# A change to a kernel

A Trainium2 kernel in raw Bass. Each change is traced through the code before it is run; then its result is given, and at the end why.

## The inputs

From the reference program:

~~~python
kernel_name = 'mk_seq_postln_d1_jaxref_r4_6ea376'
~~~

The reference program's inputs, by name, type and shape:

~~~text
L0_attn_x: float32 [1, 4096, 256]
L0_attn_Wqkv_w: float32 [256, 256]
L0_attn_Wqkv_b: float32 [256]
L0_attn_U: float32 [16, 32]
L0_attn_Wo_w: float32 [256, 256]
L0_ffn_w1_w: float32 [1024, 256]
L0_ffn_w1_s: float32 [1024]
L0_ffn_w2_w: float32 [1024, 256]
L0_ffn_w2_s: float32 [1024]
L0_ffn_h1_w: float32 [1024, 1024]
L0_ffn_h1_s: float32 [1024]
L0_ffn_h2_w: float32 [1024, 1024]
L0_ffn_h2_s: float32 [1024]
L0_ffn_w3_w: float32 [256, 1024]
L0_ffn_w3_s: float32 [256]
~~~

## The kernel

This version passes the check below. Parts that the changes do not touch are left out, as marked.

~~~python
import itertools
from contextlib import ExitStack
import numpy as np
import concourse.bass as bass
from concourse import mybir
F32, F32R, BF16, I32 = mybir.dt.float32, mybir.dt.float32r, mybir.dt.bfloat16, mybir.dt.int32
ALU = mybir.AluOpType
ACT = mybir.ActivationFunctionType
AX = mybir.AxisListType
P = 128
N, D, H = 4096, 256, 16
DK = D // H
HALF = DK // 2
NT = N // P
QW = 512
NQ = N // QW
TQ = QW // P
HT = NT // H
KT = N // P
DC = D // P
# ... lines 21 to 25 left out
KQ = 8
KEYS = KQ * P
QPB = KT // KQ
PAIRS = 2 * KT
NB_ALL = NQ * NBLK
SLOTS = 3
RING = 6
ROUND = 1.5 * 2.0 ** 23
EPS = 1e-5
YS = 2
XB, FB = 3, 4
WCHUNKS = (2 * DC * HID + 2 * HC * HID + HC * D) // QW
# ... lines 38 to 63 stand in the diff
           25: ((22, 1), (24, 0), (30, 3))}
LATE_BLOCKS = range(8, NB_ALL - 1)
LATE = [KT * _b + _u for _b in LATE_BLOCKS for _u in LATE_AT]
LATE_NUMBER = {_u: _k for _k, _u in enumerate(LATE)}
PLACES = {}
for _b in LATE_BLOCKS:
    for _u, _at in LATE_AT.items():
        for _what, (_v, _place) in zip((0, 1, "sums"), _at):
            PLACES.setdefault((KT * _b + _v, _place), []).append((_what, KT * _b + _u))
ACT_PAIRS = [(_u, _s) for _u in range(NB_ALL * KT) for _s in range(1 if _u in LATE_NUMBER else 2)]
# ... lines 74 to 86 left out
class Steps:
    def __init__(self, eng, sem, base=0):
        self.eng, self.sem, self.base, self.n = eng, sem, base, 0
    def did(self, ins):
        ins.then_inc(self.sem, 1)
        self.n += 1
    def settle(self):
        self.eng.wait_ge(self.sem, self.base + self.n)
def postln_block(nc, a, out):
    ctx = ExitStack()
    with ctx:
        def sb(name, shape, dt):
            return ctx.enter_context(nc.sbuf_tensor(name, shape, dt))
        def sem(name):
            return ctx.enter_context(nc.semaphore(name))
        KSD = nc.dram_tensor("KSD", (H, 2 * DK + 1, N), F32).ap()
        QSD = nc.dram_tensor("QSD", (H, 2 * DK + 2, N), F32).ap()
        ident = sb("ident", [P, P], F32)
        identb = sb("identb", [P, P], BF16)
        sgn = sb("sgn", [P, 2, DC, D], BF16)
        alpha = sb("alpha", [P, 2, D], F32)
# ... lines 108 to 112 left out
        sm = sb("sm", [P, 8, H], F32)
# ... lines 114 to 116 left out
        yq = sb("yq", [P, TQ, D], F32)
        same = sb("same", [P, QW], F32)
        flag = sb("flag", [1, 2], I32)
        epsc = sb("epsc", [P, 1], F32)
# ... lines 121 to 140 left out
        with ExitStack() as life:
# ... lines 142 to 145 left out
            PB, KSL, QSL, V17, accS, Y, LS, rl, first_y, first_x = scope(
                ("PB", [P, RING, 2 * QW], F32),
                ("KSL", [P, 2, 2, KEYS], F32R),
                ("QSL", [P, 2, 2, QW], F32R),
                ("V17", [P, NT, H, DK + 1], F32),
                ("accS", [P, QW], F32),
                ("Y", [P, YS, H, DK], F32),
                ("LS", [P, NB_ALL, H], F32),
                ("rl", [P, H], F32),
                ("first_y", [P, TQ * D], F32),
                ("first_x", [P, TQ, D], F32))
            mlp[True] = mlp_memory(True, weights)
            first_x1T = mlp[True][9]
            first_qb = first_y[:, 0:TQ * D // 2].bitcast(BF16).rearrange("p (i d) -> p i d", d=D)
# ... lines 160 to 166 stand in the diff
            ("rq", [P, TQ, H, DK], F32), ("rk", [P, TQ, H, DK], F32), ("rkT", [P, 2, QW], F32),
            ("sqq", [P, 2, QW], F32R), ("sqk", [P, 2, QW], F32R),
# ... lines 169 to 188 stand in the diff
        setup_full, setup_read = sem("setup_full"), sem("setup_read")
        q_high, k_high, q_abs, k_abs = sem("q_high"), sem("k_high"), sem("q_abs"), sem("k_abs")
        consts_ready, dve_s = sem("consts_ready"), sem("dve_s")
        q_first, consts_first = sem("q_first"), [sem(f"consts_first{k}") for k in range(2)]
        k_first = [sem(f"k_first{k}") for k in range(2)]
        q_out, k_out = [sem(f"q_out{g}") for g in range(NQ)], [sem(f"k_out{g}") for g in range(NQ)]
# ... lines 195 to 210 left out
        def wait_alone(eng, *waits):
            waits = [(sem, value if isinstance(value, int) else eng.to_reg(value)) for sem, value in waits]
            eng.wait_ge(consts_in, 16)
            for sem, value in waits:
                eng.wait_ge(sem, value)
        first, again = attempt("first", 3 * DK + 1), attempt("again", 3 * DK + 2)
# ... lines 217 to 288 left out
        def attend_act(act, at, n0, blocks, one):
            for pair in range(2 * blocks * KT):
                act.wait_ge(at["scores_ready"], n0 * PAIRS + (pair + 1 + one))
                if pair >= RING or one:
                    act.wait_ge(at["probs_free"], n0 * KT + (max(0, (pair - RING) // 2 + 1) + one))
# ... lines 294 to 296 left out
        def attend_dve(v, at, n0, blocks, one):
            sums = accS[:, :].rearrange("p (b f) -> p b f", f=VW)
            for b in range(blocks):
                s = Steps(v, at["dve_step"], n0 * 2 + (2 * b + 2 * one))
                v.wait_ge(at["probs_free"], n0 * KT + (b * KT + KT + one))
                if b > 0 or one:
                    v.wait_ge(at["y_ready"], n0 + (b + one))
                v.transpose(accS[:, :], ACC).then_inc(at["acc_saved"], 1)
# ... lines 305 to 310 left out
                v.tensor_tensor(Y[:, b % YS, :, :], sums[:, :, 0:DK], rl[:, :].unsqueeze(2).to_broadcast([P, H, DK]),
                                ALU.mult).then_inc(at["y_ready"], 1)
        y_rows = a["y"].rearrange("(n r) (q c) -> n (r q) c", n=NB_ALL, c=H * DK)
        def load_keys(sp, at, q, hb, rows=(0, 1)):
            k = q % QPB
            ks = KSD.rearrange("(s e) r k -> e r s k", e=2)
            for e in rows:
                for r0, r1, to in ((0, 2 * DK, 0), (DK, 2 * DK, 2 * DK)):
                    sp.dma_start(KSL[64 * e + to:64 * e + to + r1 - r0, q % 2, :, :].bitcast(F32),
                                 ks[e, r0:r1, 2 * hb:2 * hb + 2, k * KEYS:(k + 1) * KEYS]).then_inc(at["k_in"][q % 2], 16)
        def load_consts(sp, q, hb, came):
            ks = KSD.rearrange("(s e) r k -> e r s k", e=2)
            for e in range(2):
                sp.dma_start(KSL[64 * e + 3 * DK:64 * e + 3 * DK + 1, q % 2, :, :].bitcast(F32),
                             ks[e, 2 * DK:2 * DK + 1, 2 * hb:2 * hb + 2, 0:KEYS]).then_inc(came, 16)
        def load_queries(sp, at, b, hb, j, came=None):
            qs = QSD.rearrange("(s e) r k -> e r s k", e=2)
            for e in range(2):
                for r0, r1, to in ((0, DK, 0), (0, at["rows"] - DK, DK)):
                    sp.dma_start(QSL[64 * e + to:64 * e + to + r1 - r0, b % 2, :, :].bitcast(F32),
                                 qs[e, r0:r1, 2 * hb:2 * hb + 2, bass.ds(j * QW, QW)]).then_inc(came or at["q_in"][b % 2], 16)
        def attend_sp(sp, at, n0, j0, blocks, one):
# ... lines 333 to 344 left out
            for q in range(blocks * QPB):
                if q >= 2:
                    sp_wait(at["scores_ready"], n0 * PAIRS + ((q - 1) * 2 * KQ + one))
                load_keys(sp, at, q, q // QPB % NBLK)
                b = q // QPB
                if q % QPB == 1:
                    if b > 0:
                        spill(b - 1)
                    if b + 1 < blocks:
                        load_queries(sp, at, b + 1, (b + 1) % NBLK, j0 + (b + 1) // NBLK)
# ... lines 355 to 367 stand in the diff
                for k in range(TQ):
                    for c in range(DC):
                        ins = pe.transpose(turned[:, k * DC + c, :], qb[:, k, c * P:(c + 1) * P], identb[:, :])
            elif what == PR:
                pe.wait_ge(qT_saved, g + 1)
                for k in range(2):
                    for c in range(DC):
                        ins = pe.matmul(bank[:, k * D:(k + 1) * D], qTb[:, (2 * i + k) * DC + c, :], sgn[:, 0, c, :],
                                        start=c == 0, stop=c == DC - 1)
            elif what in (KT_, QT_):
                src, ready = (rk, rk_ready) if what == KT_ else (rq, rq_ready)
                pe.wait_ge(ready, 2 * g + 2)
                for k in range(TQ):
                    ins = pe.transpose(bank[:, k * P:(k + 1) * P], src[:, k, 8 * i:8 * i + 8, :].rearrange("p a f -> p (a f)"),
# ... lines 382 to 388 stand in the diff
                for half in range(2):
                    ins = pe.matmul(bank[0:H, :], nbk[:, half, :], src[:, half, :], start=half == 0, stop=half == 1)
            elif what == KM:
# ... lines 392 to 397 stand in the diff
                    eng.wait_ge(k_first[k], 64)
# ... lines 399 to 405 stand in the diff
            use = USE[what, i, g]
            bank = PS[:, bank_number[use], :]
            if what in (XT, KT_, KG, QT_):
                act.wait_ge(setup_full, use + 1)
                if what == XT:
                    if g:
                        act.wait_ge(setup_full, USE[PR, 1, g - 1] + 1)
                    act.copy(qTb[:, :, :].rearrange("p a b -> p (a b)"), bank.bitcast(BF16)).then_inc(qT_saved, 1)
                elif what == KT_:
                    if g:
# ... lines 416 to 430 stand in the diff
                    act.wait_ge(setup_full, USE[QN, 0, g - 1] + 1)
                act.activation(sqq[:, :, :], qhl[:, 0, :, :].bitcast(F32), ACT.Abs).then_inc(q_abs, 1)
        def quantise(v, s, g):
            m = mx[:, g % 2, :, :]
            src = xg[:, g % 2, :, :]
            v.wait_ge(x_in[g % 2], 16 * (g // 2) + 16)
            s.did(v.tensor_reduce(m[:, 0, :], src, AX.X, ALU.max, apply_absolute_value=True))
            s.settle()
            maxima(v, s, m)
            for i in range(TQ):
                ins = v.tensor_scalar(xq[:, i, :], src[:, i, :], m[:, 1, i:i + 1], 7.0, ALU.mult, ALU.mult)
            ins.then_inc(x_used, 1)
            v.wait_ge(x_used, g + 1)
            if g:
                v.wait_ge(setup_full, USE[XT, 0, g - 1] + 1)
            v.tensor_scalar(qb[:, :, :], xq[:, :, :], ROUND, -ROUND, ALU.add, ALU.add).then_inc(q_ready, 1)
            v.wait_ge(q_ready, g + 1)
        def rotate_queries(v, s, g):
# ... lines 449 to 457 left out
            if g:
                v.wait_ge(setup_full, USE[QT_, 1, g - 1] + 1)
            v.tensor_tensor(rq[:, :, :, 0:HALF], t[0], t[1], ALU.subtract).then_inc(rq_ready, 1)
            v.tensor_tensor(rq[:, :, :, HALF:DK], t[2], t[3], ALU.add).then_inc(rq_ready, 1)
        def keys_of(x):
            return x.rearrange("p i c f -> p (i c) f").rearrange("p (h k) f -> p h k f", h=TQ // HT)
        def rotate_keys(v, s, g):
# ... lines 465 to 472 left out
            for k, (x, y) in enumerate(((even, cos), (odd, sin), (even, sin), (odd, cos))):
                s.did(v.tensor_tensor(t[k], x, y, ALU.mult))
            s.settle()
            if g:
                v.wait_ge(setup_full, USE[KT_, 1, g - 1] + 1)
            v.tensor_tensor(rkv[:, :, :, 0:HALF], t[0], t[1], ALU.subtract).then_inc(rk_ready, 1)
            v.tensor_tensor(rkv[:, :, :, HALF:DK], t[2], t[3], ALU.add).then_inc(rk_ready, 1)
        def setup_dve(v, s, what, i, g):
            use = USE[what, i, g]
            bank = PS[:, bank_number[use], :]
            before = use < len(BEFORE)
            if what == XT:
                if before:
                    v.wait_ge(qT_saved, g + 1)
                    v.nop().then_inc(setup_read, 1)
                else:
                    v.wait_ge(setup_full, use + 1)
                    if g:
                        v.wait_ge(setup_full, USE[PR, 1, g - 1] + 1)
                    v.tensor_copy(qTb[:, :, :].rearrange("p a b -> p (a b)"), bank.bitcast(BF16)).then_inc(qT_saved, 1)
                    v.wait_ge(qT_saved, g + 1)
                    v.nop().then_inc(setup_read, 1)
            elif what == PR:
                m = mx[:, g % 2, :, :]
                v.wait_ge(setup_full, use + 1)
                for k in range(2):
                    ins = v.scalar_tensor_tensor(xq[:, 2 * i + k, :], bank[:, k * D:(k + 1) * D],
                                                 m[:, 2, 2 * i + k:2 * i + k + 1], alpha[:, 0, :], ALU.mult, ALU.mult)
                ins.then_inc(setup_read, 1)
                if i == 1:
                    v.wait_ge(setup_read, use + 1)
                    v.tensor_tensor(V17[:, g * TQ:(g + 1) * TQ, :, 0:DK], xq[:, :, :].rearrange("p i (c f) -> p i c f", f=DK),
                                    bias[:, :].rearrange("p (c f) -> p c f", f=DK).unsqueeze(1).to_broadcast([P, TQ, H, DK]),
                                    ALU.add).then_inc(proj_saved, 1)
                    v.wait_ge(proj_saved, g + 1)
            elif what == KT_:
                if before:
                    v.wait_ge(rk_saved, 2 * g + i + 1)
                    v.nop().then_inc(setup_read, 1)
                else:
                    v.wait_ge(setup_full, use + 1)
                    v.tensor_copy(rkT[:, i, :], bank).then_inc(rk_saved, 1)
# ... lines 515 to 535 stand in the diff
                    v.wait_ge(q_out[g - 1], 80)
                v.tensor_copy(sqr[:, :], bank[0:H, :]).then_inc(setup_read, 1)
            elif what == KN:
                v.wait_ge(setup_full, use + 1)
                v.tensor_reduce(kmp[:, 2 * g:2 * g + 2], bank[0:H, :].rearrange("p (u k) -> p u k", u=2), AX.X,
                                ALU.max).then_inc(setup_read, 1)
            elif what == KM:
                v.wait_ge(setup_full, use + 1)
                v.tensor_reduce(kmp[:, H:H + 1], bank[0:H, 0:H], AX.X, ALU.max).then_inc(setup_read, 1)
                v.wait_ge(setup_read, use + 1)
# ... lines 546 to 554 stand in the diff
                    rotate_queries(v, s, n)
        def store_keys(eng, g, p, halves=(0, 1)):
# ... lines 557 to 585 stand in the diff
                             sqr[:, :].bitcast(F32)).then_inc(q_out[g], 16)
            if what == KM:
                b = g // 2
                if b == 0:
                    return
                sp.wait_ge(consts_ready, b + 1)
                store_consts(sp, b)
        def store_consts(eng, b):
            eng.dma_start(KSD[BL * b:BL * b + BL, 2 * DK:2 * DK + 1, 0:KEYS].rearrange("h a k -> (h a) k"),
                          kcr[BL * b:BL * b + BL, :].bitcast(F32)).then_inc(consts_out[b], 16)
        x_rows = a["x"].rearrange("(t p) d -> p t d", p=P)
        def load_x(sp, g):
            sp.dma_start(xg[:, g % 2, :, :], x_rows[:, g * TQ:(g + 1) * TQ, :]).then_inc(x_in[g % 2], 16)
# ... lines 599 to 615 left out
        def late_scores_pe(pe, at, unit, e):
# ... lines 617 to 620 left out
            if n == 0 and e == 0:
                pe.wait_ge(setup_read, len(USE))
# ... lines 623 to 643 left out
        def first_pe(pe, at):
# ... lines 645 to 650 left out
            pe.wait_ge(setup_read, len(BEFORE))
# ... lines 652 to 656 left out
            for unit in range(NB_ALL * KT):
# ... lines 658 to 671 left out
                if n == FIRST_W:
                    pe.wait_ge(fx1T_split, 2)
                    pe.wait_ge(least_weight, 1)
                    pe.transpose(MISC[0:1, 0:P], sm[:, 5, 1:2], ident[:, :]).then_inc(weights_T, 1)
                place(unit, 2)
                if unit % KT == 0:
                    pe.wait_ge(at["acc_saved"], unit // KT + 1)
# ... lines 679 to 698 left out
        def exponentials_dve(v, s, unit):
            k = LATE_NUMBER[unit]
            for e in range(2):
                v.wait_ge(poly_scores, 2 * k + e + 1)
                v.tensor_scalar(ey[:, e * QW:(e + 1) * QW], MISC, LOG2E, -126.0, ALU.mult, ALU.max).then_inc(poly_read, 1)
# ... lines 704 to 718 left out
            v.scalar_tensor_tensor(late_dve[k % 2], ey, POW2[0], et, ALU.add, ALU.mult).then_inc(poly_ready, 1)
            v.wait_ge(poly_ready, k + 1)
        def check_dve(v, s, n):
# ... lines 722 to 729 left out
            v.nop().then_inc(weights_checked, 1)
# ... lines 731 to 1028 left out
        def feed_sp(sp, exact):
# ... lines 1030 to 1035 left out
            def load_x(g):
                k = g % XB * TQ
                for s in range(4):
                    sp.dma_start(xb[s * VW:(s + 1) * VW, k:k + TQ, :], x_v[g, s]).then_inc(x_back, 16)
# ... lines 1040 to 1060 left out
        def feed_pe(pe, exact):
# ... lines 1062 to 1098 left out
            def layer23(g, l, between):
                for o in range(HC):
                    if o >= 4:
                        pe.wait_ge(read[l], g * HC + o - 3)
                    bank = o + 5 if l == 2 else 7 + o // 2
# ... lines 1104 to 1152 left out
        def feed_act(act, exact):
            _, _, _, SL, hf, _, _, _, hidden, x1p = mlp[exact]
            x1_whole = SL[:, :, :] if exact else x1p[:, 0, :, :]
            def sqrt(call, slots):
                act.wait_ge(var_ready, call)
                act.activation(rs[:, 0, slots[0]:slots[-1] + 1, :], mv[:, slots[0]:slots[-1] + 1, :, 1], ACT.Sqrt,
                               bias=epsc[:, :]).then_inc(std_ready, 1)
# ... lines 1160 to 1186 left out
            if exact:
                for done in (yT_saved, std_ready, x1T_saved):
                    act.nop().then_inc(done, 1)
# ... lines 1190 to 1198 left out
        def feed_dve(v, exact):
            xb, yb, qb2, SL, hf, _, _, _, hidden, x1p = mlp[exact]
            def split(sf, whole, parts, ready):
                sf.did(v.tensor_copy(parts[0], whole))
                sf.settle()
                v.tensor_tensor(parts[1], whole, parts[0], ALU.subtract).then_inc(ready, 1)
# ... lines 1205 to 1211 left out
            def part_y(sf, g):
# ... lines 1213 to 1221 left out
                v.tensor_scalar(qb2[:, :, :], yq[:, :, :], ROUND, -ROUND, ALU.add, ALU.add).then_inc(y_ready, 1)
# ... lines 1223 to 1257 left out
            def gate(sf, g):
                for o in range(HC):
                    v.wait_ge(silu_saved, g * HC + o + 1)
                    v.scalar_tensor_tensor(hf[:, o % FB, :] if exact else hidden[0][:, 0, o, :], PS[:, 2 * (o % 2) + 1, :], s12[:, 1, o:o + 1],
                                           SL[:, o % 2, :], ALU.mult, ALU.mult).then_inc((l_read if exact else l_saved)[0], 1)
# ... lines 1263 to 1265 left out
            def residual(sf, g):
                xg = xb[:, bass.ds(g % XB * TQ, TQ), :]
                v.wait_ge(l_ready[3], g + 1)
                v.tensor_tensor(yq[:, :, :], out_bank, s3[:, :].unsqueeze(1).to_broadcast([P, TQ, D]),
                                ALU.mult).then_inc(l_saved[3], 1)
# ... lines 1271 to 1291 left out
            if exact:
                for done in (y_ready, var_ready, x1_ready, x1_split):
                    v.nop().then_inc(done, 1)
# ... lines 1295 to 1301 left out
            with v.Fori(1, NQ - 1) as g:
                k = body(g, True, False, (g - 1) * K + n)
                assert k == K, k
            n += (NQ - 2) * K
            n += body(NQ - 1, False, False, n)
            norms(Steps(v, dve_f, n), NQ + 2, None, NQ - 1)
        def first_keys(eng, e):
# ... lines 1309 to 1328 stand in the diff
                    sp.wait_ge(first["y_out"][k], 16 * (NB_ALL // 2))
                sp.wait_ge(attended, 1)
                feed_sp(sp, exact)
            def again_sp(sp):
                for k in range(2):
                    sp.wait_ge(first["y_out"][k], 16 * (NB_ALL // 2))
                maxima_sp(sp)
                sp.wait_ge(again["dve_step"], 2)
                with sp.Fori(0, NQ) as j:
                    attend_sp(sp, again, j * NBLK, j, NBLK, 1)
                for k in range(2):
                    sp.wait_ge(again["y_out"][k], 16 * (NB_ALL // 2) + 1)
                first_chunk_sp(sp)
            then_mlp(sp, mlp_sp, again_sp)
# ... lines 1343 to 1348 stand in the diff
            for q in range(2):
                for h in range(BL):
                    s, e = divmod(h, 2)
                    pool.dma_start(KSL[64 * e + 3 * DK:64 * e + 3 * DK + 1, q, s, :].bitcast(F32),
                                   kcr[h:h + 1, :].bitcast(F32)).then_inc(consts_first[q], 16)
            store_consts(pool, 0)
            pool.wait_ge(setup_read, len(USE))
            pool.wait_ge(q_out[NQ - 1], 80)
            pool.wait_ge(k_out[NQ - 1], 128)
            pool.wait_ge(consts_out[NBLK - 1], 16)
            for n in range(WCHUNKS):
                pool.wait_ge(first["probs_free"], IN_RING[CHECK_UNITS[n]] - PIECES + 1)
                if n >= PIECES:
                    pool.wait_ge(weights_checked, n - PIECES + 1)
                pool.dma_start(weight_piece(True, n)[0], a["mlp"][:, n * QW:(n + 1) * QW]).then_inc(wc_in[n % PIECES], 16)
            pool.wait_ge(late_free, len(LATE))
            unit = KT * (NB_ALL - 1)
            for n in range(WCHUNKS):
                piece, ready = weight_piece(True, n)
                if ready is w_in[True][2]:
                    unit += 1
                    pool.wait_ge(first["probs_free"], IN_RING[unit])
                    pool.dma_start(piece, a["mlp"][:, n * QW:(n + 1) * QW]).then_inc(ready, 16)
            def mlp_pool(pool, exact):
                pool.wait_ge(attended, 1)
                feed_pool(pool, exact)
            then_mlp(pool, mlp_pool, lambda pool: None)
# ... lines 1376 to 1400 stand in the diff
            def again_pe(pe):
                maxima_pe(pe)
                pe.nop().then_inc(again["scores_ready"], 1)
                pe.nop().then_inc(again["probs_free"], 1)
                with pe.Fori(0, NQ) as j:
                    attend_pe(pe, again, j * NBLK, NBLK, 1)
                first_chunk_again_pe(pe)
            pe.wait_ge(sums_checked, 1)
            pe.transpose(MISC[0:1, 0:P], sm[:, 5, 0:1], ident[:, :]).then_inc(sums_T, 1)
            then_mlp(pe, feed_pe, again_pe)
        @block.scalar
        def _(act):
            for dst, src in ((ident[:, :], a["ident"]), (gblk[:, :], a["mask"]), (UTt[:, :], a["UT"])):
                act.dma_start(dst, src).then_inc(consts_in, 16)
            for dst, src in ((bias[:, :], a["bias"]), (rotk[:, :, :], a["rotk"]), (rotq[:, :, :, :], a["rotq"]),
                             (s3[:, :], a["s3"]), (s12[:, :, :], a["s12"])):
# ... lines 1417 to 1426 stand in the diff
                with act.Fori(0, NQ) as j:
                    attend_act(act, again, j * NBLK, NBLK, 1)
            then_mlp(act, feed_act, again_act)
        @block.vector
        def _(v):
            s = Steps(v, dve_p)
# ... lines 1433 to 1476 stand in the diff
            first_dve(v, s, first)
            v.wait_ge(sums_T, 1)
            v.tensor_reduce(sm[0:1, 6, 0:1], MISC[0:1, 0:P], AX.X, ALU.min).then_inc(sums_checked, 1)
            v.wait_ge(sums_checked, 2)
            v.tensor_scalar(flag[:, 0:1], sm[0:1, 6, 0:1], -1.0, 1.0, ALU.mult, ALU.add).then_inc(flag_ready, 1)
            def mlp_dve(v, exact):
                v.nop().then_inc(attended, 1)
                feed_dve(v, exact)
            def again_dve(v):
# ... lines 1486 to 1489 left out
                v.memset(ACC, 0.0).then_inc(again["acc_saved"], 2)
                v.nop().then_inc(again["y_ready"], 1)
                for k in range(YS):
                    v.nop().then_inc(again["y_out"][k], 1)
# ... lines 1494 to 1497 left out
def kernel(**inputs):
# ... lines 1499 to 1507 left out
    rq = rot_tables(p[:, None] + P * np.arange(NT)[None, :])
    rk = rot_tables(H * (p[:, None, None] + P * np.arange(HT)[None, :, None]) + np.arange(H)[None, None, :])
    def rows(w, n):
# ... lines 1511 to 1538 left out
~~~

## The check

Each version is built for the chip and then run in the instruction-level simulator with its race detector on. The run must end, and the outputs must be finite and agree with the reference within bounds. A version can fail by a data race, a semaphore race, a deadlock, NaN or inf, wrong values, a read of memory that it has not written, or a refusal by the build. The simulator fills memory that was never written with NaN and refuses most reads of bytes that still belong to an earlier tile.

## Change 1, to the kernel above

~~~diff
--- before.py
+++ after.py
@@ -38,26 +38,26 @@
 SUM_LOW, SUM_HIGH = 1e-26, 1e37
 SHIFT = 0.04
 WPIECES = [2 * DC * HID // QW, HC * HID // QW, HC * HID // QW, HC * D // QW]
-XT, PR, KT_, KG, KN, KM, QT_, QN = "XT", "PR", "KT", "KG", "KN", "KM", "QT", "QN"
-BEFORE = [(XT, 0, 0), (PR, 0, 0), (PR, 1, 0), (KT_, 0, 0), (KT_, 1, 0), (XT, 0, 1), (KG, 0, 0), (KG, 1, 0),
-          (QT_, 0, 0), (QT_, 1, 0), (PR, 0, 1), (PR, 1, 1), (KN, 0, 0), (QN, 0, 0), (KT_, 0, 1), (KT_, 1, 1),
-          (KG, 0, 1), (KG, 1, 1), (KN, 0, 1), (KM, 0, 1), (XT, 0, 2), (PR, 0, 2), (PR, 1, 2)]
+XT, PR, KT_, KG, KN, KM, QT_, QN, WS, WT = "XT", "PR", "KT", "KG", "KN", "KM", "QT", "QN", "WS", "WT"
+BEFORE = [(XT, 0, 0), (PR, 0, 0), (PR, 1, 0), (XT, 0, 1), (PR, 0, 1), (PR, 1, 1), (KT_, 0, 0), (KT_, 1, 0), (KG, 0, 0),
+          (KG, 1, 0), (KN, 0, 0), (QT_, 0, 0), (QT_, 1, 0), (QN, 0, 0), (KT_, 0, 1), (KT_, 1, 1), (KG, 0, 1), (KG, 1, 1),
+          (KN, 0, 1), (KM, 0, 1)]
 VISITS = ((XT, 0, 2), (PR, 0, 4), (PR, 1, 6), (QT_, 0, 12), (QT_, 1, 14), (QN, 0, 17), (KT_, 0, 19), (KT_, 1, 21),
           (KG, 0, 24), (KG, 1, 26), (KN, 0, 29), (KM, 0, 33))
-SETUP_AT = {3: (QT_, 0, 1), 5: (QT_, 1, 1), 8: (QN, 0, 1)}
+SETUP_AT = {3: (QT_, 0, 1), 5: (QT_, 1, 1), 8: (QN, 0, 1), 11: (WS, 0, 0), 16: (WT, 0, 0)}
 for _g in range(2, NQ):
     for _what, _i, _u in VISITS:
         if (_what, _i, _g) not in BEFORE and (_what != KM or _g % 2):
             assert _u + KT * (_g - 2) not in SETUP_AT
             SETUP_AT[_u + KT * (_g - 2)] = (_what, _i, _g)
-AFTER = {(PR, 1, 0): [("keys", 0), ("quantise", 1), ("queries", 0)], (PR, 1, 1): [("keys", 1)],
-         (QN, 0, 0): [("quantise", 2)], (PR, 1, 2): [("queries", 1)], (QT_, 1, 1): [("queries", 2)]}
+AFTER = {(PR, 1, 0): [("keys", 0)], (PR, 1, 1): [("queries", 0)], (KT_, 1, 0): [("keys", 1)],
+         (KM, 0, 1): [("quantise", 2), ("queries", 1)]}
 for _g in range(2, NQ):
     AFTER[QT_, 1, _g] = [("keys", _g)]
-    if _g > 2:
-        AFTER[PR, 1, _g] = [("queries", _g)]
+    AFTER[PR, 1, _g] = [("queries", _g)]
     if _g < NQ - 1:
         AFTER[KG, 1, _g] = [("quantise", _g + 1)]
+AFTER[QN, 0, 1] = [("means", 0)]
 USE = {_v: _k for _k, _v in enumerate(BEFORE + [SETUP_AT[_u] for _u in sorted(SETUP_AT)])}
 assert len(USE) == len(BEFORE) + len(SETUP_AT)
 LATE_AT = {1: ((0, 1), (2, 1), (11, 3)), 11: ((5, 1), (9, 1), (19, 1)), 14: ((12, 3), (17, 1), (26, 0)),
@@ -160,7 +160,7 @@
             MK, MQ, mrow = scope(("MK", [P, N], F32R), ("MQ", [P, N], F32R), ("mrow", [P, 2, P], F32R))
         with ExitStack() as life:
             mlp[False] = mlp_memory(False, weight_tiles(life, False))
-        (TD, TP, xg, xq, qb, rq, rk, rkT, sqq, sqk, qhl, khl, sqr, kcr, rotq, rotk, bias, UTt, gblk, ones, nbk,
+        (TD, TP, xg, xq, qb, rq, rk, rkT, sqq, sqk, qhl, khl, sqr, kcr, rotq, rotk, bias, UTt, gblk, gblk_1, ones, nbk,
          kmp) = scope(
             ("TD", [P, 4 * QW], F32), ("TP", [P, 4 * QW], F32),
             ("xg", [P, 2, TQ, D], F32), ("xq", [P, TQ, D], F32), ("qb", [P, TQ, D], BF16),
@@ -169,20 +169,26 @@
             ("qhl", [P, 2, 2, QW], F32R), ("khl", [P, 2, 2, QW], F32R),
             ("sqr", [H, QW], F32R), ("kcr", [H, KEYS], F32R),
             ("rotq", [P, 2, NT, HALF], F32), ("rotk", [P, 2, HT * H * HALF], F32), ("bias", [P, D], F32),
-            ("UTt", [2 * DK, P], F32), ("gblk", [P, P], F32), ("ones", [P, KEYS], F32),
+            ("UTt", [2 * DK, P], F32), ("gblk", [P, P], F32), ("gblk_1", [P, P], F32), ("ones", [P, KEYS], F32),
             ("nbk", [P, 2, H], F32R), ("kmp", [H, 4 * H], F32))
         PS = ctx.enter_context(nc.psum_tensor("PS", [P, 8, QW], F32))
         ACC, MISC = PS[:, 6, :], PS[:, 7, :]
         MISCB = MISC.bitcast(BF16).rearrange("p (a b) -> p a b", b=P)
         SGNB = PS[:, 4, :].bitcast(BF16).rearrange("p (a b) -> p a b", b=P)
-        W = TD[:, 0:1024].rearrange("p (w c d) -> p w c d", w=2, d=D)
-        WA = TD[:, 1024:2048].rearrange("p (w c d) -> p w c d", w=2, d=D)
-        WB = TP[:, 0:1024].rearrange("p (w c d) -> p w c d", w=2, d=D)
-        WSG = TP[:, 1024:1536].bitcast(BF16).rearrange("p (w c d) -> p w c d", w=2, d=D)
+        flat = yq[:, :, :].rearrange("p i d -> p (i d)")
+        W = [w.rearrange("p (c d) -> p c d", d=D) for w in (TD[:, 0:512], flat[:, 0:512])]
+        WA = [w.rearrange("p (c d) -> p c d", d=D) for w in (TD[:, 512:1024], flat[:, 512:1024])]
+        WB = [w.rearrange("p (c d) -> p c d", d=D) for w in (TP[:, 0:512], same[:, :])]
+        WSG = [w.bitcast(BF16).rearrange("p (c d) -> p c d", d=D) for w in (TP[:, 512:768], accS[:, 0:256])]
+        khl_1 = [w.bitcast(F32R).rearrange("p (i k) -> p i k", k=QW) for w in (
+            first_y[:, :], first_x[:, :, :].rearrange("p i d -> p (i d)"))]
+        khl_0 = [khl[:, p, :, :] for p in range(2)]
+        qhl_0 = [qhl[:, p, :, :] for p in range(2)]
         wc = [yq[:, :, :].rearrange("p i d -> p (i d)")[:, k * QW:(k + 1) * QW] for k in range(2)]
         wc16 = [qTb[:, 4 * k:4 * k + 4, :].rearrange("p a b -> p (a b)") for k in range(2)]
-        consts_in, tables_in, weights_in, x_in = sem("consts_in"), sem("tables_in"), sem("weights_in"), [sem(f"x_in{k}") for k in range(2)]
-        dve_set, pe_set = sem("dve_set"), sem("pe_set")
+        consts_in, tables_in, weights_in, x_in = (sem("consts_in"), sem("tables_in"), [sem(f"weights_in{k}") for k in range(2)],
+                                                  [sem(f"x_in{k}") for k in range(2)])
+        dve_set, pe_set, pool_set, dve_o = sem("dve_set"), sem("pe_set"), sem("pool_set"), sem("dve_o")
         dve_p, dve_c = sem("dve_p"), sem("dve_c")
         x_used, q_ready, proj_saved, qT_saved = sem("x_used"), sem("q_ready"), sem("proj_saved"), sem("qT_saved")
         rq_ready, rk_ready, rk_saved = sem("rq_ready"), sem("rk_ready"), sem("rk_saved")
@@ -355,13 +361,50 @@
             spill(blocks - 1)
         BANKS = (7, 0, 1, 2, 3, 4, 5)
         bank_number = {use: BANKS[use % len(BANKS)] if use < len(BEFORE) else 7 for use in USE.values()}
+        O_MEANS, O_SIGNS = 4, 11
+        S_MEANS, S_SIGNS = 4, 10
         bank_before = {use: max([k for k in range(use) if bank_number[k] == bank_number[use]], default=-1)
                        for use in USE.values()}
+        def means_pe(pe, k, total, rows):
+            pe.matmul(total, ones[:, 0:P], sm[:, 0, k * DC:(k + 1) * DC], start=True, stop=True)
+            for c in range(DC):
+                ins = pe.matmul(rows[:, c * P:(c + 1) * P], ones[:, 0:P], accS[:, c * P:(c + 1) * P], start=True, stop=True)
+            return ins
+        def signs_pe(pe, k, turned):
+            for c in range(DC):
+                for r in range(DC):
+                    ins = pe.transpose(turned[:, c * 2 + r, :], WSG[k][:, r, c * P:(c + 1) * P], identb[:, :])
+            return ins
+        def sums_dve(v, s, k):
+            v.wait_ge(weights_in[k], 16)
+            s.did(v.tensor_reduce(sm[:, 0, k * DC:(k + 1) * DC], W[k], AX.X, ALU.add, apply_absolute_value=True))
+            s.settle()
+            s.did(v.tensor_scalar(sm[:, 1, k * DC:(k + 1) * DC], sm[:, 0, k * DC:(k + 1) * DC], 1.0 / D, None, ALU.mult))
+            s.settle()
+            for c in range(DC):
+                s.did(v.tensor_scalar(accS[:, c * P:(c + 1) * P], ident[:, :], sm[:, 1, k * DC + c:k * DC + c + 1], None,
+                                      ALU.mult))
+        def signs_dve(v, s, k, total):
+            s.did(v.tensor_reduce(sm[:, 2, k:k + 1], total, AX.X, ALU.add))
+            s.settle()
+            s.did(v.tensor_scalar(sm[:, 3, k:k + 1], sm[:, 2, k:k + 1], 0.05 / (D * D), None, ALU.mult))
+            s.did(v.tensor_scalar(sm[:, 3, 2 + k:3 + k], sm[:, 2, k:k + 1], -0.05 / (D * D), None, ALU.mult))
+            s.settle()
+            s.did(v.tensor_scalar(WA[k], W[k], sm[:, 3, k:k + 1], None, ALU.is_ge))
+            s.did(v.tensor_scalar(WB[k], W[k], sm[:, 3, 2 + k:3 + k], None, ALU.is_le))
+            s.settle()
+            s.did(v.tensor_tensor(WSG[k], WA[k], WB[k], ALU.subtract))
         def setup_pe(pe, what, i, g):
             use = USE[what, i, g]
             bank = PS[:, bank_number[use], :]
             if bank_before[use] >= 0:
                 pe.wait_ge(setup_read, bank_before[use] + 1)
+            if what == WS:
+                pe.wait_ge(dve_o, O_MEANS)
+                ins = means_pe(pe, 1, bank[:, 0:DC], bank[:, D:2 * D])
+            if what == WT:
+                pe.wait_ge(dve_o, O_SIGNS)
+                ins = signs_pe(pe, 1, bank.bitcast(BF16).rearrange("p (a b) -> p a b", b=P))
             if what == XT:
                 pe.wait_ge(q_ready, g + 1)
                 turned = bank.bitcast(BF16).rearrange("p (a b) -> p a b", b=P)
@@ -382,7 +425,7 @@
                                        ident[:, :])
             elif what == KG:
                 pe.wait_ge(rk_saved, 2 * g + i + 1)
-                ins = pe.matmul(bank, gblk[:, :], rkT[:, i, :], start=True, stop=True)
+                ins = pe.matmul(bank, gblk_1[:, :], rkT[:, i, :], start=True, stop=True)
             elif what in (KN, QN):
                 src, ready = (sqk, k_abs) if what == KN else (sqq, q_abs)
                 pe.wait_ge(ready, g + 1)
@@ -392,6 +435,10 @@
                 pe.wait_ge(setup_read, USE[KN, 0, g] + 1)
                 ins = pe.transpose(bank[0:H, 0:H], kmp[:, 0:H], ident[0:H, 0:H])
             ins.then_inc(setup_full, 1)
+        def parts_of(what, g):
+            if what == KG:
+                return khl_1 if g == 1 else khl_0
+            return qhl_0
         def keys_stored(eng, g):
             if g == 1:
                 for k in range(2):
@@ -399,7 +446,8 @@
             eng.wait_ge(k_out[g], 64 if g == 1 else 128)
         def stored_before(eng, what, g):
             if what == KG:
-                keys_stored(eng, g - 1)
+                if g > 1:
+                    keys_stored(eng, g - 1 if g > 2 else 0)
             else:
                 eng.wait_ge(q_out[g - 1], 80)
         def setup_act(act, what, i, g):
@@ -416,15 +464,15 @@
                         act.wait_ge(setup_full, USE[KG, i, g - 1] + 1)
                     act.copy(rkT[:, i, :], bank).then_inc(rk_saved, 1)
                 else:
-                    hl, high = (khl, k_high) if what == KG else (qhl, q_high)
+                    high = k_high if what == KG else q_high
                     if i == 0 and g:
                         stored_before(act, what, g)
-                    act.copy(hl[:, 0, i, :], bank).then_inc(high, 1)
+                    act.copy(parts_of(what, g)[0][:, i, :], bank).then_inc(high, 1)
             if what == KG and i == 1:
                 act.wait_ge(k_high, 2 * g + 2)
                 if g:
                     act.wait_ge(setup_full, USE[KN, 0, g - 1] + 1)
-                act.activation(sqk[:, :, :], khl[:, 0, :, :].bitcast(F32), ACT.Abs).then_inc(k_abs, 1)
+                act.activation(sqk[:, :, :], parts_of(KG, g)[0].bitcast(F32), ACT.Abs).then_inc(k_abs, 1)
             if what == QT_ and i == 1:
                 act.wait_ge(q_high, 2 * g + 2)
                 if g:
@@ -515,21 +563,20 @@
                     v.wait_ge(rk_saved, 2 * g + i + 1)
                     v.nop().then_inc(setup_read, 1)
             elif what in (KG, QT_):
-                hl, high = (khl, k_high) if what == KG else (qhl, q_high)
+                (hi, lo), high = parts_of(what, g), k_high if what == KG else q_high
                 v.wait_ge(setup_full, use + 1)
                 if i == 0 and g:
                     stored_before(v, what, g)
                     v.wait_ge(k_abs if what == KG else q_abs, g)
                 if not before:
-                    v.tensor_copy(hl[:, 0, i, :], bank).then_inc(high, 1)
+                    v.tensor_copy(hi[:, i, :], bank).then_inc(high, 1)
                 v.wait_ge(high, 2 * g + i + 1)
-                v.tensor_tensor(hl[:, 1, i, :], bank, hl[:, 0, i, :].bitcast(F32), ALU.subtract).then_inc(setup_read, 1)
+                v.tensor_tensor(lo[:, i, :], bank, hi[:, i, :].bitcast(F32), ALU.subtract).then_inc(setup_read, 1)
                 if not before and i == 1:
                     sq, there, total = (sqk, k_abs, KN) if what == KG else (sqq, q_abs, QN)
                     if g:
                         v.wait_ge(setup_full, USE[total, 0, g - 1] + 1)
-                    v.scalar_tensor_tensor(sq[:, :, :], hl[:, 0, :, :].bitcast(F32), -1.0, hl[:, 0, :, :].bitcast(F32),
-                                           ALU.mult, ALU.max).then_inc(there, 1)
+                    v.scalar_tensor_tensor(sq[:, :, :], hi.bitcast(F32), -1.0, hi.bitcast(F32), ALU.mult, ALU.max).then_inc(there, 1)
             elif what == QN:
                 v.wait_ge(setup_full, use + 1)
                 if g:
@@ -546,9 +593,23 @@
                 if g > 1:
                     v.wait_ge(consts_out[g // 2 - 1], 16)
                 v.tensor_scalar(kcr[:, :], ones[0:H, :], kmp[:, H:H + 1], -SHIFT, ALU.mult, ALU.mult).then_inc(consts_ready, 1)
+            elif what == WS:
+                s_o = Steps(v, dve_o)
+                s_o.n = O_MEANS
+                v.wait_ge(setup_full, use + 1)
+                s_o.did(v.tensor_copy(alpha[:, 1, :], bank[:, D:2 * D]))
+                signs_dve(v, s_o, 1, bank[:, 0:DC])
+                s_o.settle()
+                v.nop().then_inc(setup_read, 1)
+            elif what == WT:
+                v.wait_ge(setup_full, use + 1)
+                v.tensor_copy(sgn[:, 1, :, :].rearrange("p c d -> p (c d)"),
+                              bank.bitcast(BF16)[:, 0:DC * D]).then_inc(setup_read, 1)
             for task, n in AFTER.get((what, i, g), []):
                 if task == "quantise":
                     quantise(v, s, n)
+                elif task == "means":
+                    sums_dve(v, Steps(v, dve_o), 1)
                 elif task == "keys":
                     rotate_keys(v, s, n)
                 else:
@@ -557,29 +618,28 @@
             for half in halves:
                 for u in range(2):
                     eng.dma_start(KSD[2 * g + u, (1 - p) * DK:(2 - p) * DK, half * (N // 2):(half + 1) * (N // 2)].rearrange(
-                        "f (c k) -> c f k", c=8), khl[:, p, half, u * 256:(u + 1) * 256].bitcast(F32)).then_inc(k_out[g], 16)
+                        "f (c k) -> c f k", c=8), parts_of(KG, g)[p][:, half, u * 256:(u + 1) * 256].bitcast(F32)).then_inc(k_out[g], 16)
         def store_first_keys(eng, p, q):
             for u in range(2):
                 eng.dma_start(KSD[2 + u, (1 - p) * DK:(2 - p) * DK, q * KEYS:(q + 1) * KEYS].rearrange(
-                    "f (c k) -> c f k", c=4), khl[64 * q:64 * q + 64, p, 0, u * 256:(u + 1) * 256].bitcast(F32)).then_inc(
+                    "f (c k) -> c f k", c=4), khl_1[p][64 * q:64 * q + 64, 0, u * 256:(u + 1) * 256].bitcast(F32)).then_inc(
                         k_first[q], 16)
+        def store_queries(eng, g, p):
+            for half in range(2):
+                eng.dma_start(QSD[8 * half:8 * half + 8, p * DK:(p + 1) * DK, g * QW:(g + 1) * QW],
+                              qhl[:, p, half, :].bitcast(F32)).then_inc(q_out[g], 16)
         def store_setup(sp, what, i, g):
-            if what == XT and g + 1 < NQ and g:
+            if what == XT and g + 1 < NQ:
                 sp.wait_ge(x_used, g)
                 load_x(sp, g + 1)
             if what == KG and i == 1:
                 sp.wait_ge(setup_read, USE[KG, 1, g] + 1)
-                if g == 1:
-                    store_first_keys(sp, 1, 0)
-                else:
-                    for p in range(2):
-                        store_keys(sp, g, p)
+                for p in range(2):
+                    store_keys(sp, g, p)
             if what == QT_ and i == 1:
                 sp.wait_ge(setup_read, USE[QT_, 1, g] + 1)
                 for p in range(2):
-                    for half in range(2):
-                        sp.dma_start(QSD[8 * half:8 * half + 8, p * DK:(p + 1) * DK, g * QW:(g + 1) * QW],
-                                     qhl[:, p, half, :].bitcast(F32)).then_inc(q_out[g], 16)
+                    store_queries(sp, g, p)
             if what == QN:
                 sp.wait_ge(setup_read, USE[QN, 0, g] + 1)
                 sp.dma_start(QSD[:, 2 * DK:2 * DK + 1, g * QW:(g + 1) * QW].rearrange("h a k -> (h a) k"),
@@ -1309,20 +1369,31 @@
             eng.wait_ge(k_out[0], 128)
             eng.wait_ge(k_first[0], 64)
             load_keys(eng, first, 0, 0, (e,))
-            store_first_keys(eng, 1 - e, 1)
-            store_keys(eng, 1, 1 - e, (1,))
         @block.sync
         def _(sp):
             load_x(sp, 0)
-            for k, w in enumerate(("Wqkv", "Wo")):
-                sp.dma_start(W[:, k, :, :], a[w].rearrange("(c p) d -> p c d", p=P)).then_inc(weights_in, 16)
+            sp.dma_start(W[0], a["Wqkv"].rearrange("(c p) d -> p c d", p=P)).then_inc(weights_in[0], 16)
             load_x(sp, 1)
-            for v in BEFORE:
-                store_setup(sp, *v)
-                if v == (KG, 1, 1):
-                    first_keys(sp, 0)
-                    sp.wait_ge(k_first[1], 64)
-                    load_keys(sp, first, 1, 0)
+            sp.dma_start(W[1], a["Wo"].rearrange("(c p) d -> p c d", p=P)).then_inc(weights_in[1], 16)
+            sp.wait_ge(x_used, 1)
+            load_x(sp, 2)
+            sp.wait_ge(k_high, 2)
+            store_keys(sp, 0, 0)
+            sp.wait_ge(q_high, 2)
+            store_queries(sp, 0, 0)
+            sp.wait_ge(setup_read, USE[KG, 1, 0] + 1)
+            store_keys(sp, 0, 1)
+            sp.wait_ge(setup_read, USE[QT_, 1, 0] + 1)
+            store_queries(sp, 0, 1)
+            store_setup(sp, QN, 0, 0)
+            sp.wait_ge(setup_read, USE[KG, 0, 1] + 1)
+            store_first_keys(sp, 1, 0)
+            store_first_keys(sp, 1, 1)
+            first_keys(sp, 0)
+            sp.wait_ge(setup_read, USE[KG, 1, 1] + 1)
+            store_keys(sp, 1, 1, (1,))
+            sp.wait_ge(k_first[1], 64)
+            load_keys(sp, first, 1, 0)
             first_sp(sp, first)
             def mlp_sp(sp, exact):
                 for k in range(2):
@@ -1343,6 +1414,10 @@
             sp.wait_ge(stored, 64 * NQ)
         @block.gpsimd
         def _(pool):
+            pool.memset(ones[:, :], 1.0).then_inc(pool_set, 1)
+            pool.memset(nbk[:, :, :].bitcast(F32), 0.0).then_inc(pool_set, 1)
+            pool.memset(V17[:, :, :, DK:DK + 1], 1.0).then_inc(pool_set, 1)
+            pool.memset(kmp[:, :], 0.0).then_inc(pool_set, 1)
             pool.wait_ge(q_out[0], 80)
             load_queries(pool, first, 0, 0, 0, q_first)
             pool.wait_ge(consts_ready, 1)
@@ -1376,25 +1451,15 @@
         @block.tensor
         def _(pe):
             pe.wait_ge(consts_in, 16 * 3)
+            pe.wait_ge(pool_set, 4)
+            pe.matmul(PS[:, 3, 0:P], UTt[:, :], UTt[:, :], start=True, stop=True).then_inc(pe_set, 1)
+            pe.wait_ge(dve_s, S_MEANS)
+            means_pe(pe, 0, PS[:, 0, 0:DC], PS[:, 1, 0:D]).then_inc(pe_set, 1)
             pe.wait_ge(dve_set, 1)
             setup_pe(pe, *BEFORE[0])
-            pe.wait_ge(dve_set, 3)
-            ins = pe.matmul(PS[:, 0, 0:2 * DC], ones[:, 0:P], sm[:, 0, 0:2 * DC], start=True, stop=True)
-            ins.then_inc(pe_set, 1)
-            pe.wait_ge(dve_set, 7)
-            for k in range(2):
-                for c in range(DC):
-                    ins = pe.matmul(PS[:, 1 + k, c * P:(c + 1) * P], ones[:, 0:P], accS[:, (k * DC + c) * P:(k * DC + c + 1) * P],
-                                    start=True, stop=True)
-            ins.then_inc(pe_set, 1)
-            pe.matmul(PS[:, 3, 0:P], UTt[:, :], UTt[:, :], start=True, stop=True).then_inc(pe_set, 1)
-            pe.wait_ge(dve_set, 8)
-            for k in range(2):
-                for c in range(DC):
-                    for r in range(DC):
-                        ins = pe.transpose(SGNB[:, k * 4 + c * 2 + r, :], WSG[:, k, r, c * P:(c + 1) * P], identb[:, :])
-            ins.then_inc(pe_set, 1)
-            pe.wait_ge(dve_set, 13)
+            pe.wait_ge(dve_s, S_SIGNS)
+            signs_pe(pe, 0, SGNB).then_inc(pe_set, 1)
+            pe.wait_ge(dve_set, 4)
             for v in BEFORE[1:]:
                 setup_pe(pe, *v)
             first_pe(pe, first)
@@ -1417,10 +1482,11 @@
                 act.dma_start(dst, src).then_inc(tables_in, 16)
             for v in BEFORE:
                 setup_act(act, *v)
-                if v == (KG, 1, 1):
+                if v == (KG, 0, 1):
                     store_first_keys(act, 0, 0)
-                if v == (XT, 0, 2):
-                    first_keys(act, 1)
+            store_first_keys(act, 0, 1)
+            store_keys(act, 1, 0, (1,))
+            first_keys(act, 1)
             first_act(act, first)
             def again_act(act):
                 act.nop().then_inc(again["probs_ready"], 1)
@@ -1433,44 +1499,26 @@
             v.wait_ge(consts_in, 16 * 3)
             v.tensor_copy(identb[:, :], ident[:, :]).then_inc(dve_set, 1)
             at_first = Steps(v, dve_s)
-            quantise(v, at_first, 0)
-            v.memset(ones[:, :], 1.0).then_inc(dve_set, 1)
-            v.wait_ge(weights_in, 32)
-            v.tensor_reduce(sm[:, 0, 0:2 * DC], W.rearrange("p w c d -> p (w c) d"), AX.X, ALU.add,
-                            apply_absolute_value=True).then_inc(dve_set, 1)
-            s.did(v.memset(epsc[:, :], EPS))
-            s.did(v.memset(V17[:, :, :, DK:DK + 1], 1.0))
-            s.did(v.memset(nbk[:, :, :].bitcast(F32), 0.0))
-            s.did(v.memset(kmp[:, :], 0.0))
-            v.wait_ge(dve_set, 3)
-            s.did(v.tensor_scalar(sm[:, 1, 0:4], sm[:, 0, 0:4], 1.0 / D, None, ALU.mult))
-            s.settle()
-            for k in range(4):
-                v.tensor_scalar(accS[:, k * P:(k + 1) * P], ident[:, :], sm[:, 1, k:k + 1], None, ALU.mult).then_inc(dve_set, 1)
-            v.wait_ge(pe_set, 1)
-            s.did(v.tensor_reduce(sm[:, 2, 0:2], PS[:, 0, 0:4].rearrange("p (w c) -> p w c", w=2), AX.X, ALU.add))
-            s.settle()
-            s.did(v.tensor_scalar(sm[:, 3, 0:2], sm[:, 2, 0:2], 0.05 / (D * D), None, ALU.mult))
-            s.did(v.tensor_scalar(sm[:, 3, 2:4], sm[:, 2, 0:2], -0.05 / (D * D), None, ALU.mult))
-            s.settle()
-            for k in range(2):
-                s.did(v.tensor_scalar(WA[:, k, :, :], W[:, k, :, :], sm[:, 3, k:k + 1], None, ALU.is_ge))
-                s.did(v.tensor_scalar(WB[:, k, :, :], W[:, k, :, :], sm[:, 3, 2 + k:3 + k], None, ALU.is_le))
-            s.settle()
-            v.tensor_tensor(WSG, WA, WB, ALU.subtract).then_inc(dve_set, 1)
+            sums_dve(v, at_first, 0)
+            assert at_first.n == S_MEANS
+            quantise(v, s, 0)
+            v.wait_ge(pe_set, 2)
+            signs_dve(v, at_first, 0, PS[:, 0, 0:DC])
+            assert at_first.n == S_SIGNS
+            v.tensor_copy(alpha[:, 0, :], PS[:, 1, 0:D]).then_inc(dve_set, 1)
+            v.tensor_tensor(gblk_1[:, :], PS[:, 3, 0:P], gblk[:, :], ALU.mult).then_inc(dve_set, 1)
+            v.wait_ge(pe_set, 3)
+            v.tensor_copy(sgn[:, 0, :, :].rearrange("p c d -> p (c d)"),
+                          SGNB[:, 0:4, :].rearrange("p a b -> p (a b)")).then_inc(dve_set, 1)
+            v.wait_ge(dve_set, 4)
+            quantise(v, s, 1)
+            v.wait_ge(pool_set, 4)
             for half in range(2):
                 s.did(v.tensor_scalar(nbk[:, half, 8 * half:8 * half + 8], gblk[:, 0:P:DK], DK ** 0.5, None, ALU.mult))
-            s.settle()
-            v.wait_ge(pe_set, 4)
-            v.tensor_copy(alpha[:, 0, :], PS[:, 1, 0:D]).then_inc(dve_set, 1)
-            v.tensor_copy(alpha[:, 1, :], PS[:, 2, 0:D]).then_inc(dve_set, 1)
-            v.tensor_tensor(gblk[:, :], PS[:, 3, 0:P], gblk[:, :], ALU.mult).then_inc(dve_set, 1)
-            v.tensor_copy(sgn[:, :, :, :].rearrange("p w c d -> p (w c d)"),
-                          SGNB[:, 0:8, :].rearrange("p a b -> p (a b)")).then_inc(dve_set, 1)
-            v.memset(ACC, 0.0).then_inc(dve_set, 1)
-            v.wait_ge(dve_set, 13)
+            s.did(v.memset(epsc[:, :], EPS))
+            s.did(v.memset(ACC, 0.0))
+            s.settle()
             v.wait_ge(tables_in, 16 * 5)
-            s = at_first
             for k in BEFORE:
                 setup_dve(v, s, *k)
             v.nop().then_inc(first["acc_saved"], 1)
~~~

### Trace

1. Hunks, in order.
 - Names and tables: WS and WT are added. BEFORE shrinks from 23 to 20 uses. SETUP_AT gains units 11 and 16. AFTER is redistributed.
 - Buffers: gblk_1 is new (512 bytes per partition). W, WA, WB and WSG become per-weight lists over TD/TP for k=0 and yq/same/accS for k=1. khl_1 lies over first_y and first_x.
 - Semaphores: weights_in splits in two; pool_set and dve_o are new.
 - Helpers means_pe, signs_pe, sums_dve and signs_dve; new WS/WT branches in setup_pe and setup_dve.
 - parts_of selects khl_1 for g=1; stored_before skips g=1 and maps g=2 to group 0.
 - store_keys and store_first_keys use parts_of/khl_1; store_queries is new; store_setup loses its g==1 case.
 - first_keys loses its two stores. SP gets a hand-written order. Pool gets four memsets. The PE and DVE preludes are rewritten. ACT stores after (KG, 0, 1) and after the loop.

2. Step counts. sums_dve does 1 reduce, 1 scale and 2 diagonals: 4, which is S_MEANS. signs_dve does 1+2+2+1 = 6, giving 10 = S_SIGNS. The output weight starts at 4, adds the alpha copy and then 6, giving 11 = O_SIGNS. These agree.

3. Can the prelude deadlock? PE waits pool_set 4, issues the UT matmul (pe_set 1), waits dve_s 4, and runs the means (pe_set 2). It then waits dve_set 1 and q_ready 1 for XT 0, then dve_s 10, and issues the signs (pe_set 3). DVE reaches dve_s 4 and q_ready 1 without any PE wait, then waits pe_set 2, reaches 10, and waits pe_set 3. dve_set reaches 1+1+1+1 = 4, which PE waits for. quantise(1) needs setup_full 1, supplied by XT 0, already issued by PE. No cycle.

4. Prelude banks. UT uses bank 3, the means banks 0 and 1, XT 0 bank 7, SGNB bank 4. DVE reads banks 0 and 1 after pe_set 2, while PE may write only 7 and 4. BEFORE[1:] starts at bank 0 only after dve_set 4, behind the alpha, gblk_1 and sgn copies. ACC is bank 6, which BANKS does not contain. The bank question ends there.

5. SETUP_AT collisions for g=2: 2, 4, 6, 12, 14, 17, 19, 21, 24, 26, 29, against 3, 5, 8, 11, 16. All are distinct. queries(1) after KM waits for QT_(1,0), which is in BEFORE; queries(2) at unit 6 waits for QT_(1,1) at unit 5. Both waits look back.

6. x loads. SP loads 0, 1, then 2 after x_used 1, whose slot 0 was read by quantise(0). XT for g=2 later waits x_used 2 and loads 3 into slot 1. x_in[0] reaches 32 for g=2, matching 16*(2//2)+16. Correct.

7. DMA counts. k_out[0]: two calls of store_keys, each 2 halves by 2 u, 8 DMAs = 128. q_out[0]: 4 high/low stores plus the QN row = 80. k_first[0]: SP p=1 two DMAs, ACT p=0 two, 64; k_first[1] the same. k_out[1]: 2 from SP and 2 from ACT = 64. Every threshold is met.

8. Reuse of khl. At g=2, `keys_stored(eng, g - 1 if g > 2 else 0)` waits k_out[0] 128 before khl is rewritten, and group 1 lives in khl_1, so its stores do not matter there. At g=3 it waits k_out[2]. That is the right owner each time. The writes of first_y and first_x by later stages stand in lines left out.

9. Weight 1 aliases. WS has PE read accS[:, 0:256], and DVE writes WSG[1] over it only after setup_full. WT transposes it at unit 16, while the ACC transpose into accS comes at a block's end, first at unit 31. alpha[:, 1] and sgn[:, 1] are written at units 11 and 16, before the MLP. The unprinted CHECK_UNITS govern when yq is reused as wc; not guessed at.

10. Pool memsets of ones, nbk, V17's last column and kmp carry pool_set, four in total. PE waits 4 before ones; DVE waits 4 before the nbk scalars and everything in the setup loop. kmp and kcr uses follow that wait. No unwritten read appears.

11. SP stores. `sp.wait_ge(k_high, 2)` covers both ACT copies of khl high for g=0; `sp.wait_ge(q_high, 2)` covers qhl high. Low parts wait on setup_read of KG(1,0) and QT_(1,0). `store_first_keys(sp, 1, 0)` and `(sp, 1, 1)` follow `setup_read, USE[KG, 0, 1] + 1`, the DVE write of khl_1[1][:, 0, :]. Half 1 waits for KG(1,1). Each SP source has a completion wait.

12. ACT stores. What orders the new early store? ACT runs setup_act(KG, 0, 1): it waits setup_full and issues `act.copy(parts_of(what, g)[0][:, i, :], bank).then_inc(high, 1)`, with i=0 writing khl_1[0][:, 0, :] and raising k_high from 2 to 3. The next block is `if what == KG and i == 1: act.wait_ge(k_high, 2 * g + 2)`, false for i=0. The QT_ block is false too, and setup_act returns. Then `if v == (KG, 0, 1): store_first_keys(act, 0, 0)`.

13. store_first_keys is printed whole: for u in 0, 1 it issues `eng.dma_start(... khl_1[p][64 * q:64 * q + 64, 0, u * 256:(u + 1) * 256] ...)`, and contains no wait. With p=0, q=0 the source is partitions 0..63 of khl_1[0][:, 0, 0:512], the bytes the copy has just been issued to write.

14. Does ACT's own order close it? The Trainium skill's PSUM page says a sequencer waits only for prior instructions to be dispatched, not completed; its DMA page puts needed waits on the issuing sequencer and says DMA engines do not wait themselves. So the DMA can read while the ACTIVATE is still writing. The old placement after (KG, 1, 1) had `k_high, 4` waited for inside setup_act; moving the call to (KG, 0, 1) left that wait behind it. Nothing else orders the pair, and a wait for k_high 3 exists only on DVE, which does not gate ACT.

15. Remaining ACT stores: `store_first_keys(act, 0, 1)` and `store_keys(act, 1, 0, (1,))` follow the loop, where KG(1,1) has already waited k_high 4, so those are ordered. first_keys(act, 1) then waits k_out[0] and k_first[0].

16. Weighing. The one fault found is the unordered write by the ACT copy and read by the ACT-queue DMA on khl_1[0], partitions 0..63, present on every schedule since no semaphore links them. Should timing let the DMA read early, it would store stale bytes, but the race detector should meet the missing edge first. The forecast is a data race.

Verdict before the run: it fails with a data race (chance of passing: 9 in 100).

### Result

The version failed with a semaphore race.

~~~text
SemaphoreRace: DVE (I-28348) increments semaphore 120:setup_read from 14 to 15 and is not ordered after PE (I-2182)'s wait for it >= 9, which can be met by DVE (I-28333) (incremented it to 9) and also by this update: on hardware the wait may pass after either.
~~~

## Trying a fix

PE's wait for 9 is use 15, (KT_, 1, 1): it reuses the bank of use 8, (KG, 0, 0), whose tensor_tensor makes the count 9. The increment to 15 is use 14, (KT_, 0, 1): `v.nop().then_inc(setup_read, 1)`. That nop waits only for rk_saved 3, a chain through use 14's PE wait for 8, so it can count before use 8 has finished reading. The old order had quantise(2), with its completion waits, after use 13; the new BEFORE and AFTER leave none between uses 8 and 14. The nop must wait for the `use` earlier increments, in the early KT_ branch. The PR waits already cover XT. Separately, the early `store_first_keys(act, 0, 0)` lacks the k_high 3 wait, as steps 12 to 14 found; it is mended too.

~~~diff
--- before.py
+++ after.py
@@ -556,4 +556,5 @@
             elif what == KT_:
                 if before:
+                    v.wait_ge(setup_read, use)
                     v.wait_ge(rk_saved, 2 * g + i + 1)
                     v.nop().then_inc(setup_read, 1)
@@ -1484,4 +1485,5 @@
                 setup_act(act, *v)
                 if v == (KG, 0, 1):
+                    act.wait_ge(k_high, 3)
                     store_first_keys(act, 0, 0)
             store_first_keys(act, 0, 1)
~~~

At use 14 DVE waits for its own 14 earlier increments, so the nop follows the ninth and cannot replace it; uses 6, 7 and 15 get the same guard. These waits look back only, so no deadlock follows, and no count changes. The k_high 3 wait orders the early ACT store after its copy. The remaining risk is first_y and first_x, reused in left-out lines while group 1's stores may still read them. Chance of passing: 68 in 100.

The patched version passed the check.

The pass confirms that the count race is gone and that no further fault stops the check; the patched version was not run on a chip. The patch cures the fault. It gives up letting DVE's sequencer run past unfinished work at use 14; the printed waits already protect uses 6 and 7, and the new wait at use 14 also protects use 15, whose nop comes directly after it. No run tested the `k_high` wait alone, so its need rests on the code.

## Why change 1 failed

The PSUM page of the Trainium skill says that a nop's increment can fire before earlier engine work completes. Until the change, `(QN, 0, 0): [("quantise", 2)]` protected this nop: waits on later DVE work, such as `v.wait_ge(q_ready, g + 1)`, drained the earlier increments. The change moved it behind `(KM, 0, 1)`. A chip could be harmed: bank 0 overwritten, or a collision.

The trace in hindsight. No step traced the `setup_read` increments. Step 4 is false where it says "The bank question ends there": it covered only the prelude banks, and the reuse of a bank by a later use in `BEFORE` rests on `setup_read`. Step 5 checked the moved `AFTER` tasks only for "Both waits look back", not for the DVE waits that left with `quantise(2)`. The nop rule that step 14 itself cited for ACT, applied to DVE, would have shown the early increment.

Step 11's "Each SP source has a completion wait" is also false: SP's waits for 10 and 13 on the same counter could likewise be met early by nops, so the stores of low parts were not proved ordered.

The unordered ACT store of steps 12 to 14 is a sound second finding from the printed code. The message does not report it, and no run showed it; the patched version has `act.wait_ge(k_high, 3)` before that store. Step 16 erred in forecasting from it alone that the run would report a data race, with no trace of the counters.

To carry over. When work is moved out from between an engine's compute instructions and a nop that increments the same semaphore, check which completion wait still precedes the nop, and recount the lower thresholds that other engines wait for.
